# A change to a kernel

A Trainium2 kernel in Tile. Each change is traced through the code before it is run; then its result is given, and at the end why.

## The inputs

From the reference program:

~~~python
kernel_name = 'mk_conv_attn_hybrid_d2_conv_nchw128_12d5b2'
~~~

The reference program's inputs, by name, type and shape:

~~~text
x: float32 [4, 128, 64, 64]
L0_conv_ln_w: float32 [128]
L0_conv_ln_b: float32 [128]
L0_conv_lc_fc1_w: float32 [128, 1, 3, 3]
L0_conv_lc_fc1_b: float32 [128]
L0_conv_lc_ln_w: float32 [128]
L0_conv_lc_ln_b: float32 [128]
L0_conv_lc_fc2_w: float32 [128, 128]
L0_conv_lc_fc2_b: float32 [128]
L0_conv_in_proj_w: float32 [128, 32]
L0_conv_conv1d_w: float32 [64, 4]
L0_conv_conv1d_b: float32 [64]
L0_conv_x_proj_w: float32 [34, 64]
L0_conv_dt_proj_w: float32 [64, 2]
L0_conv_dt_proj_b: float32 [64]
L0_conv_A_log: float32 [64, 16]
L0_conv_D_skip: float32 [64]
L0_conv_out_proj_w: float32 [32, 64]
L0_conv_proj_w: float32 [128, 128]
L0_conv_proj_b: float32 [128]
L0_conv_skip_scale: float32 [1]
L1_attn_W_qkv: float32 [128, 384]
L1_attn_b_qkv: float32 [384]
L1_attn_W_proj: float32 [128, 128]
L1_attn_b_proj: float32 [128]
L1_ffn_router_w: float32 [128, 8]
L1_ffn_router_b: float32 [8]
L1_ffn_expert_w: float32 [8, 128, 128]
L1_ffn_expert_b: float32 [8, 128]
~~~

## The kernel

This version passes the check below. Lines that stand in the diff are not repeated here, as marked.

~~~python
from contextlib import ExitStack
import concourse.bass as bass
import concourse.tile as tile
from concourse import mybir
# ... lines 5 to 11 stand in the diff
AX = mybir.AxisListType
PSUM = bass.MemoryType.PSUM
DRAM = bass.MemoryType.DRAM
P = 128
C = 128
EPS = 1e-5
BLK = 512
NT = BLK // P
IMG = 64
ROWS = BLK // IMG
WP = IMG + 2
DI = 64
NST = 16
DH = 32
# ... lines 26 to 33 stand in the diff
    nc = tc.nc
    x, out = t["x"], t["out"]
    B, _, L = x.shape
    NB = L // BLK
    def pool(name, bufs=1, space=None):
        return ctx.enter_context(
            tc.tile_pool(name=name, bufs=bufs) if space is None
            else tc.tile_pool(name=name, bufs=bufs, space=space)
        )
    const = pool("const")
    small = pool("small", 4)
    lp = pool("lp", 2)
    ap = pool("ap", 2)
    psum = pool("psum", 2, PSUM)
    dram = pool("dram", 1, DRAM)
    def load(name, shape=None, src=None, once=False):
# ... lines 50 to 62 stand in the diff
    ones2, ones4 = (const.tile([P, P], F32R, name=f"ones{k}") for k in (2, 4))
    for o, k in ((ones2, 2), (ones4, 4)):
        nc.gpsimd.memset(o.bitcast(F32), 0.0)
        nc.gpsimd.memset(o[0:k, :].bitcast(F32), 1.0)
    nc.gpsimd.memset(ones4[0:2, :].bitcast(F32), 0.0)
    gmat = load("gmat")
    lnw, lnb, lcw, lcb = (load(k) for k in ("lnw", "lnb", "lcw", "lcb"))
    fc1b, fc2T, wconv = (load(k) for k in ("fc1b", "fc2T", "wconv"))
    inz, cb, dtb, dsk, sel = (load(k) for k in ("inz", "cb", "dtb", "dsk", "sel"))
    wbc = load("wbc")
    wout, projT = (load(k) for k in ("wout", "projT"))
    wq, wk, wv, bq, bk, wp = (load(k) for k in ("wq", "wk", "wv", "bq", "bk", "wp"))
    rw, ew = (load(k) for k in ("rw", "ew"))
    skip = load("skip", [P, 1], t["skip"].partition_broadcast(P))
    bv = load("bv", [P, C], t["bv"].partition_broadcast(P))
    rb = load("rb", [P, NE], t["rb"].partition_broadcast(P))
    def halves(hi, lo, src):
        nc.vector.tensor_copy(hi, src)
        nc.vector.tensor_sub(lo, src, hi.bitcast(F32))
    biases = const.tile([P, NE * C], F32R, name="biases")
    nc.gpsimd.memset(biases.bitcast(F32), 0.0)
    def bias_rows(name, r, at):
# ... lines 85 to 93 stand in the diff
                    out=biases[r + k : r + k + 1, at + a : at + a + m].bitcast(F32),
                    in_=hl[k].bitcast(F32),
                )
        return biases[:, at : at + n]
    eb = bias_rows("eb", 0, 0)
    fc2b, projb, bp = (bias_rows(k, 2, C * i) for i, k in enumerate(("fc2b", "projb", "bp")))
    inx = load("inx")
    cw = load("cw", once=True)
    nc.vector.tensor_mul(inx, inx, cw)
    amat = load("alog")
    nc.scalar.activation(amat, amat, AF.Exp)
# ... lines 105 to 111 stand in the diff
    nc.gpsimd.memset(zeros, 0.0)
    y0d = [dram.tile([C, WP * WP], F32, name=f"y0d{k}") for k in range(2)]
    xnd = [dram.tile([C, L + 3], F32, name=f"xnd{k}") for k in range(2)]
    for k in range(2):
        y = y0d[k].rearrange("p (r w) -> p r w", w=WP)
        for edge in (y[:, 0, :], y[:, WP - 1, :], y[:, :, 0], y[:, :, WP - 1]):
            nc.sync.dma_start(out=edge, in_=zeros)
        nc.sync.dma_start(out=xnd[k][:, 0:3], in_=zeros[:, 0:3])
    ones = const.tile([P, DH], F32, name="ones")
    nc.gpsimd.memset(ones, 1.0)
    vd = [
        [dram.tile([P, NT * NH, 2 * DH], F32, name=f"vd{k}_{i}") for i in range(NB)] for k in range(2)
    ]
    for v in vd[0] + vd[1]:
        nc.sync.dma_start(out=v[:, :, DH:], in_=ones[:, None, :].to_broadcast([P, NT * NH, DH]))
    class Ring:
        def __init__(self, tiles):
            self.tiles, self.at = tiles, 0
        def next(self):
            self.at += 1
            return self.tiles[(self.at - 1) % len(self.tiles)]
    vts = Ring([const.tile([P, NT, 2 * DH], F32, name=f"vt{k}") for k in range(11)])
    for v in vts.tiles:
        nc.gpsimd.memset(v[:, :, DH:], 1.0)
    shifts = Ring([const.tile([P, BLK], F32R, name=f"shift{k}") for k in range(2)])
# ... lines 137 to 161 stand in the diff
        for j in range(NT):
            nc.vector.bn_stats(out=st[:, j, :], in_=src[:, j, :])
        for j in range(NT):
            nc.vector.bn_aggr(out=mv[:, j, :], in_=st[:, j, :])
        rs = inv_sqrt(mv[:, :, 1], NT)
        mr = small.tile([P, NT], F32, name="mr")
        nc.vector.scalar_tensor_tensor(mr, mv[:, :, 0], -1.0, rs, ALU.mult, ALU.mult)
        for j in range(NT):
# ... lines 170 to 189 stand in the diff
            )
        n = len(lhs) - 1
# ... lines 192 to 234 stand in the diff
            nc.sync.dma_start(
# ... lines 236 to 244 stand in the diff
                nc.sync.dma_start(
                    out=c.rearrange("p r w -> p (r w)"),
                    in_=window(
                        y0D, 32 * g * WP * WP + WP * ROWS * i,
                        [[WP, 3], [WP * WP, 32], [1, ROWS * WP]],
                    ),
# ... lines 251 to 279 stand in the diff
                nc.sync.dma_start(
                    out=s, in_=window(
                        xnD, 32 * c * (L + 3) + i * BLK, [[1, 4], [L + 3, 32], [1, BLK]]
# ... lines 283 to 415 stand in the diff
                )
                d = dram.tile([NH, 2 * wide, DH, BLK], F32, name=f"{name}d", bufs=2 * NB)
                for k, a in enumerate((hi, lo)):
# ... lines 419 to 454 stand in the diff
            for kb in range(NB):
                k = ap.tile([P, BLK], F32R, name="k", bufs=9)
                nc.sync.dma_start(
                    out=k.bitcast(F32),
                    in_=m.kd[kb][h].rearrange("g d n -> (g d) n")[None].to_broadcast(
                        [2, 2 * DH, BLK]
# ... lines 461 to 467 stand in the diff
                vs.append(v)
            return ks, vs
        heads, queries, shift = {}, {}, {}
        ao = [dram.tile([P, NT, NH, DH], F32, name="aod", bufs=NB + 2) for _ in range(NB)]
        def row_max(h, qb):
            if qb == 0:
                heads[h] = stacks(h)
            q = ap.tile([P, BLK], F32R, name="q", bufs=3)
            nc.sync.dma_start(out=q.bitcast(F32), in_=m.qd[qb][h].rearrange("g d n -> (g d) n"))
            queries[h, qb] = q
# ... lines 478 to 484 stand in the diff
                    nc.vector.tensor_reduce(mx[:, j, kb : kb + 1], sc, AX.X, ALU.max)
                    yield
            neg = small.tile([P, NT], F32, name="neg")
# ... lines 488 to 494 stand in the diff
            ms = small.tile([2 * NT, P], F32, name="ms", bufs=2)
            nc.vector.tensor_copy(ms, ps[0 : 2 * NT, 0:P])
            s = shifts.next()
            nc.sync.dma_start(
                out=s[0:2, :].bitcast(F32).rearrange("a (j n) -> a j n", n=P), in_=ms
            )
            shift[h, qb] = s
# ... lines 502 to 513 stand in the diff
                )
                pT = ap.tile([P, BLK], F32, name="pT", bufs=4)
                nc.scalar.activation(pT, sc, AF.Exp, scale=ATT_SCALE)
                pTs.append((pT, vs[kb][:, j, :]))
                if k % 2:
                    for u in range(2):
                        pT, v = pTs[u]
                        nc.tensor.matmul(
                            av[64 * u : 64 * u + 64, :], lhsT=v, rhs=pT, start=k == 1, stop=k == n - 1
# ... lines 523 to 531 stand in the diff
            nc.vector.reciprocal(rden, sums[:, :, DH : DH + 1])
            ah = ap.tile([P, NT, DH], F32, name="ah", bufs=2)
            nc.vector.tensor_mul(ah, sums[:, :, 0:DH], rden.to_broadcast([P, NT, DH]))
            nc.sync.dma_start(out=ao[qb][:, :, h, :], in_=ah)
        def finished(qb):
# ... lines 537 to 555 stand in the diff
                    start=True, stop=True,
                )
            lg = routed("lg")
            nc.vector.tensor_add(
                lg, ps[:, 0 : NT * NE].rearrange("p (j e) -> p j e", e=NE),
                rb[:, None, :].to_broadcast(wide),
            )
            mx = routed("mxe", 1)
            nc.vector.tensor_reduce(mx, lg, AX.X, ALU.max)
            pr = routed("pr")
            nc.vector.tensor_sub(pr, lg, mx.to_broadcast(wide))
            nc.scalar.activation(pr, pr, AF.Exp)
            nc.vector.tensor_reduce(mx, pr, AX.X, ALU.add)
            nc.vector.reciprocal(mx, mx)
            nc.vector.tensor_mul(pr, pr, mx.to_broadcast(wide))
            revb = rev[:, None, :].to_broadcast(wide)
            def largest(src, tag):
                top, f, pick = routed(f"top{tag}", 1), routed(f"f{tag}", 1), routed(f"pick{tag}")
                nc.vector.tensor_reduce(top, src, AX.X, ALU.max)
                nc.vector.tensor_tensor(pick, src, top.to_broadcast(wide), ALU.is_equal)
                nc.vector.tensor_mul(pick, pick, revb)
                nc.vector.tensor_reduce(f, pick, AX.X, ALU.max)
                nc.vector.tensor_tensor(pick, pick, f.to_broadcast(wide), ALU.is_equal)
                return top, pick
            top1, pick1 = largest(pr, 1)
            rest = routed("rest")
            nc.vector.scalar_tensor_tensor(rest, pick1, -2.0, pr, ALU.mult, ALU.add)
            top2, pick2 = largest(rest, 2)
            nc.vector.tensor_add(pick1, pick1, pick2)
            nc.vector.tensor_mul(pr, pr, pick1)
# ... lines 586 to 596 stand in the diff
                        ex, lhsT=xf[:, j * P : (j + 1) * P], rhs=ewf[:, s], start=False, stop=True
                    )
                    for k in range(NE // 2):
                        e = NE // 2 * u + k
                        nc.vector.scalar_tensor_tensor(
# ... lines 602 to 636 stand in the diff
    c0 = {k[len("L0_conv_") :]: a for k, a in f.items() if k.startswith("L0_conv_")}
    def col(a):
        return a.reshape(-1, 1)
    def row(a):
        return a.reshape(1, -1)
    def twice(a):
        return np.concatenate([a, a])
    def zeros(*s):
        return np.zeros(s, np.float32)
    wconv = zeros(3, 32, NG, 3, 32)
    fc1 = c0["lc_fc1_w"].reshape(NG, 32, 3, 3)
    for k in range(32):
        wconv[:, k, :, :, k] = fc1[:, k].transpose(1, 0, 2)
    inx = np.concatenate([c0["in_proj_w"][:DI].T] * 4)
    inz = zeros(P, DI)
    inz[96:] = c0["in_proj_w"][DI:].T
    cw = np.repeat(c0["conv1d_w"].T, 32, axis=0)
    wout, wbc = zeros(2, DI, 2, 32), zeros(2, DI, 2, NST, 2)
    xdt, dtT = zeros(4, P), zeros(4, P)
    for c in range(2):
        d = slice(DI * c, DI * c + DI)
        wout[c, :, c] = c0["out_proj_w"].T
        wbc[c, :, c] = c0["x_proj_w"][2:].reshape(2, NST, DI).transpose(2, 1, 0)
        xdt[2 * c : 2 * c + 2, d] = c0["x_proj_w"][:2]
        dtT[2 * c : 2 * c + 2, d] = c0["dt_proj_w"].T
    alog = c0["A_log"].reshape(2, 4, 8, NST).transpose(3, 2, 1, 0).reshape(P, 4, 2)
    sel = zeros(NST, 8, 4, 32)
    for g in range(4):
        for k in range(8):
            sel[:, k, g, 8 * g + k] = 1.0
    w = f["L1_attn_W_qkv"].reshape(C, C, 3)
    bw = f["L1_attn_b_qkv"].reshape(C, 3)
    x = f["x"]
    laid = {
        "x": x.reshape(x.shape[0], C, -1),
        "gmat": np.kron(np.eye(C // 4), np.full((4, 4), 0.25)).astype(np.float32),
        "lnw": col(c0["ln_w"]), "lnb": col(c0["ln_b"]),
        "lcw": col(c0["lc_ln_w"]), "lcb": col(c0["lc_ln_b"]),
        "wconv": wconv.reshape(96, NG, 3, 32), "fc1b": col(c0["lc_fc1_b"]),
        "fc2T": c0["lc_fc2_w"].T, "fc2b": row(c0["lc_fc2_b"]),
        "inx": inx, "inz": inz, "cw": cw, "cb": col(twice(c0["conv1d_b"])),
        "xdt": xdt, "dtT": dtT, "dtb": col(twice(c0["dt_proj_b"])),
        "wbc": wbc.reshape(P, 64), "alog": alog, "sel": sel.reshape(P, 4, 32),
        "dsk": col(twice(c0["D_skip"])), "wout": wout.reshape(P, 64),
        "projT": c0["proj_w"].T, "projb": row(c0["proj_b"]), "skip": c0["skip_scale"],
        "wq": w[:, :, 0], "wk": w[:, :, 1], "wv": w[:, :, 2],
        "bq": col(bw[:, 0]), "bk": col(bw[:, 1]), "bv": bw[:, 2],
        "wp": f["L1_attn_W_proj"], "bp": row(f["L1_attn_b_proj"]),
        "rw": f["L1_ffn_router_w"], "rb": f["L1_ffn_router_b"],
        "ew": f["L1_ffn_expert_w"].transpose(1, 0, 2), "eb": row(f["L1_ffn_expert_b"]),
    }
    return {k: np.ascontiguousarray(a) for k, a in laid.items()}
def kernel(**inputs):
    import concourse.bacc as bacc
    from concourse.bass_utils import run_bass_kernel_spmd
    laid = _laid_out(inputs)
    nc = bacc.Bacc("TRN2", target_bir_lowering=False, num_devices=1)
    t = {
        k: nc.dram_tensor(f"in_{k}", a.shape, mybir.dt.from_np(a.dtype), kind="ExternalInput").ap()
        for k, a in laid.items()
    }
    t["out"] = nc.dram_tensor("out", laid["x"].shape, F32, kind="ExternalOutput").ap()
    with tile.TileContext(nc, schedule_with_timeline_sim=True) as tc:
        conv_mamba_attn_moe_kernel(tc, t)
    r = run_bass_kernel_spmd(nc, [{f"in_{k}": a for k, a in laid.items()}], core_ids=[0])
    return r.results[0]["out"].reshape(inputs["x"].shape)
~~~

## The check

Each version is built for the chip and then run in the instruction-level simulator with its race detector on. The run must end, and the outputs must be finite and agree with the reference within bounds. A version can fail by a data race, a semaphore race, a deadlock, NaN or inf, wrong values, a read of memory that it has not written, or a refusal by the build. The simulator fills memory that was never written with NaN and refuses most reads of bytes that still belong to an earlier tile. Tile gives a tile its slot at its first write; tiles of one tag take their slots in the order in which the code first writes them, while other ready work may be reordered; a deadlock over slots is found when the kernel is built.

## Change 1, to the kernel above

~~~diff
--- before.py
+++ after.py
@@ -5,7 +5,6 @@
 from concourse.masks import make_identity
 from concourse._compat import with_exitstack
 F32 = mybir.dt.float32
-I32 = mybir.dt.int32
 F32R = mybir.dt.float32r
 AF = mybir.ActivationFunctionType
 ALU = mybir.AluOpType
@@ -26,8 +25,9 @@
 NH = 4
 NE = 8
 NG = C // 32
-TMP = 9
-L0_STEPS = 520
+BANKS = {"sc1": 2, "sc2": 2, "av": 1, "y": 1, "wk": 1, "da": 1}
+L0_STEPS = 800
+LEAD = 10
 ATT_SCALE = 1.0 / (128.0**0.5)
 @with_exitstack
 def conv_mamba_attn_moe_kernel(ctx: ExitStack, tc: tile.TileContext, t: dict):
@@ -50,13 +50,15 @@
         src = t[name] if src is None else src
         shape = list(shape or src.shape)
         w = (
-            lp.tile(shape, F32, tag="tmp", name=f"w_{name}", bufs=TMP) if once
+            lp.tile(shape, F32, tag="tmpI", name=f"w_{name}", bufs=5) if once
             else const.tile(shape, F32, name=f"w_{name}")
         )
         nc.sync.dma_start(out=w, in_=src)
         return w
     ident = const.tile([P, P], F32, name="ident")
     make_identity(nc, ident)
+    mhalf = const.tile([P, NT], F32, name="mhalf")
+    nc.gpsimd.memset(mhalf, -0.5)
     rev = const.tile([P, NE], F32, name="rev")
     for e in range(NE):
         nc.gpsimd.memset(rev[:, e : e + 1], float(NE - e))
@@ -85,9 +87,9 @@
         n = t[name].shape[-1]
         for a in range(0, n, BLK):
             m = min(n - a, BLK)
-            row = lp.tile([1, BLK], F32, tag="tmp", name="row", bufs=TMP)[:, 0:m]
+            row = lp.tile([1, BLK], F32, tag="tmpI", name="row", bufs=5)[:, 0:m]
             nc.sync.dma_start(out=row, in_=t[name][:, a : a + m])
-            hl = [lp.tile([1, BLK], F32R, tag="tmp", name="hl", bufs=TMP)[:, 0:m] for _ in range(2)]
+            hl = [lp.tile([1, BLK], F32R, tag="tmpI", name="hl", bufs=5)[:, 0:m] for _ in range(2)]
             halves(*hl, row)
             for k in range(2):
                 nc.sync.dma_start(
@@ -105,7 +107,7 @@
     nc.vector.tensor_scalar_mul(amat, amat, -1.0)
     xdt, dtT = load("xdt", once=True), load("dtT", once=True)
     wdt = const.tile([P, P], F32, name="wdt")
-    pw = psum.tile([P, BLK], F32, tag="wk", name="pw")
+    pw = psum.tile([P, BLK], F32, tag="wk", name="pw", bufs=BANKS["wk"])
     nc.tensor.matmul(pw[:, 0:P], lhsT=xdt, rhs=dtT, start=True, stop=True)
     nc.vector.tensor_copy(wdt, pw[:, 0:P])
     zeros = const.tile([P, WP], F32, name="zeros")
@@ -137,25 +139,25 @@
     for s in shifts.tiles:
         nc.gpsimd.memset(s.bitcast(F32), 0.0)
     state = const.tile([P, 2, 4, 4], F32, name="state")
-    def work(name, shape=(P, BLK)):
-        return psum.tile(list(shape), F32, tag="wk", name=name)
-    def tmp(name, shape=(P, BLK), dt=F32, where=lp):
-        n = TMP if where is lp else 4
-        return where.tile(list(shape), dt, tag="tmp", name=name, bufs=n)
+    class Place:
+        def __init__(self, name, bufs, pool, bank="wk"):
+            self.name, self.bufs, self.pool, self.bank = name, bufs, pool, bank
+        def tmp(self, name, shape=(P, BLK), dt=F32):
+            return self.pool.tile(list(shape), dt, tag=f"tmp{self.name}", name=name, bufs=self.bufs)
+        def work(self, name, shape=(P, BLK)):
+            return bank(self.bank, name, shape)
+        def at(self, bank):
+            return Place(self.name, self.bufs, self.pool, bank)
+    def bank(tag, name, shape=(P, BLK)):
+        return psum.tile(list(shape), F32, tag=tag, name=name, bufs=BANKS[tag])
+    F, Lc, I, Cl = (Place(n, k, lp) for n, k in (("F", 2), ("L", 2), ("I", 5), ("C", 4)))
+    A = Place("A", 3, ap)
     def inv_sqrt(var, n):
-        v = small.tile([P, n], F32, name="v")
-        nc.vector.tensor_scalar_add(v, var, EPS)
         r = small.tile([P, n], F32, name="rs")
-        nc.vector.tensor_scalar(
-            r.bitcast(I32), v.bitcast(I32), -0.5, float(0x5F3759DF), ALU.mult, ALU.add
-        )
-        s = small.tile([P, n], F32, name="sq")
-        for _ in range(4):
-            nc.vector.tensor_mul(s, r, r)
-            nc.vector.scalar_tensor_tensor(s, s, -0.5, v, ALU.mult, ALU.mult)
-            nc.vector.scalar_tensor_tensor(r, s, 1.5, r, ALU.add, ALU.mult)
+        nc.vector.tensor_scalar_add(r, var, EPS)
+        nc.gpsimd.tensor_tensor(r, r, mhalf[:, 0:n], ALU.pow)
         return r
-    def normalised(src, where, dst=None):
+    def normalised(src, at, dst=None):
         dst = src if dst is None else dst
         st = small.tile([P, NT, 6], F32, name="st")
         mv = small.tile([P, NT, 2], F32, name="mv")
@@ -170,20 +172,21 @@
             nc.scalar.activation(
                 dst[:, j, :], src[:, j, :], AF.Identity, bias=mr[:, j : j + 1], scale=rs[:, j : j + 1]
             )
-        return transposed(dst)
-    def settled(ps, where):
-        xt = tmp("xt", (P, NT, C), where=where)
+        return transposed(dst, at)
+    def settled(ps, at):
+        xt = at.tmp("xt", (P, NT, C))
         nc.scalar.copy(xt, ps)
         return xt
-    def transposed(src):
-        ps = work("ps_t")
+    def transposed(src, at):
+        ps = at.work("ps_t")
         for j in range(NT):
             nc.tensor.transpose(ps[:, j * P : (j + 1) * P], src[:, j, :], ident)
         return ps
-    def by_token(src):
-        return transposed(src.rearrange("p (j q) -> p j q", q=P)).rearrange("p (j c) -> p j c", c=C)
-    def token_major(lhs, rhs, bias=None):
-        ps = work("ps_k", (P, NT, C))
+    def by_token(src, at):
+        ps = transposed(src.rearrange("p (j q) -> p j q", q=P), at)
+        return ps.rearrange("p (j c) -> p j c", c=C)
+    def token_major(at, lhs, rhs, bias=None):
+        ps = at.work("ps_k", (P, NT, C))
         if bias is not None:
             nc.tensor.matmul(
                 ps, lhsT=ones4, rhs=bias[:, None, :].to_broadcast([P, NT, C]), start=True, stop=False
@@ -192,43 +195,60 @@
         for j in range(NT):
             for i, (a, w) in enumerate(zip(lhs, rhs)):
                 nc.tensor.matmul(
-                    ps[:, j, :], lhsT=a(j), rhs=w, start=bias is None and i == 0,
-                    stop=i == n and (bias is None or j == NT - 1),
+                    ps[:, j, :], lhsT=a[:, j * P : (j + 1) * P], rhs=w,
+                    start=bias is None and i == 0, stop=i == n and (bias is None or j == NT - 1),
                 )
         return ps
-    def cols(a):
-        return lambda j: a[:, j * P : (j + 1) * P]
     def window(d, offset, dims):
         return bass.AP(tensor=d.tensor, offset=d.offset + offset, ap=dims)
+    def together(*streams):
+        left = [[0, n, g] for n, g in streams]
+        while left:
+            s = min(left, key=lambda s: (s[0] + 0.5) / s[1])
+            s[0] += 1
+            try:
+                next(s[2])
+            except StopIteration:
+                left.remove(s)
+                continue
+            yield
     class Image:
         pass
     def layer0(b, m):
         m.td, m.qd, m.kd = [], [], []
         y0D, xnD = y0d[b % 2], xnd[b % 2]
-        def xblk(i):
-            xb = tmp("xb")
+        y0b, res, prep, gates = {}, {}, {}, {}
+        fF, fL, fI, fC = (F.at("sc1"), Lc.at("sc2"), I, Cl.at("sc1")) if b == 0 else (F, Lc, I, Cl)
+        da_banks = ("da", "av") if b == 0 else ("da",)
+        def xblk(i, at):
+            xb = at.tmp("xb")
             nc.sync.dma_start(out=xb, in_=x[b][:, i * BLK : (i + 1) * BLK])
             return xb
-        gst = small.tile([P, NB, 6], F32, name="gst")
-        for i in range(NB):
-            nc.vector.bn_stats(out=gst[:, i, :], in_=xblk(i))
-        gmv = small.tile([P, 2], F32, name="gmv")
-        nc.vector.bn_aggr(out=gmv, in_=gst)
-        gps = work("gps")
-        nc.tensor.matmul(gps[:, 0:1], lhsT=gmat, rhs=gmv[:, 0:1], start=True, stop=True)
-        gm = small.tile([P, 1], F32, name="gm")
-        nc.vector.tensor_copy(gm, gps[:, 0:1])
-        gd = small.tile([P, 1], F32, name="gd")
-        nc.vector.tensor_sub(gd, gmv[:, 0:1], gm)
-        gv = small.tile([P, 1], F32, name="gv")
-        nc.vector.scalar_tensor_tensor(gv, gd, gd, gmv[:, 1:2], ALU.mult, ALU.add)
-        gps2 = work("gps2")
-        nc.tensor.matmul(gps2[:, 0:1], lhsT=gmat, rhs=gv, start=True, stop=True)
-        gr = inv_sqrt(gps2[:, 0:1], 1)
+        def groups():
+            gst = small.tile([P, NB, 6], F32, name="gst")
+            for i in range(NB):
+                nc.vector.bn_stats(out=gst[:, i, :], in_=xblk(i, fF))
+                yield
+            gmv = small.tile([P, 2], F32, name="gmv")
+            nc.vector.bn_aggr(out=gmv, in_=gst)
+            gps = fF.work("gps")
+            nc.tensor.matmul(gps[:, 0:1], lhsT=gmat, rhs=gmv[:, 0:1], start=True, stop=True)
+            m.gm = small.tile([P, 1], F32, name="gm")
+            nc.vector.tensor_copy(m.gm, gps[:, 0:1])
+            gd = small.tile([P, 1], F32, name="gd")
+            nc.vector.tensor_sub(gd, gmv[:, 0:1], m.gm)
+            gv = small.tile([P, 1], F32, name="gv")
+            nc.vector.scalar_tensor_tensor(gv, gd, gd, gmv[:, 1:2], ALU.mult, ALU.add)
+            gps2 = fF.work("gps2")
+            nc.tensor.matmul(gps2[:, 0:1], lhsT=gmat, rhs=gv, start=True, stop=True)
+            m.gr = inv_sqrt(gps2[:, 0:1], 1)
+            yield
         def first(i):
-            gn = xblk(i)
-            nc.vector.tensor_scalar(gn, gn, gm, gr, ALU.subtract, ALU.mult)
-            ps = normalised(settled(by_token(gn), lp), lp)
+            gn = xblk(i, fF)
+            nc.vector.tensor_scalar(gn, gn, m.gm, m.gr, ALU.subtract, ALU.mult)
+            xt = settled(by_token(gn, fF), fF)
+            yield
+            ps = normalised(xt, fF)
             y0 = lp.tile([P, BLK], F32, name="y0", bufs=3)
             nc.scalar.activation(y0, ps, AF.Identity, bias=lnb, scale=lnw)
             s = 1 + ROWS * i
@@ -236,9 +256,10 @@
                 out=y0D.rearrange("p (r w) -> p r w", w=WP)[:, s : s + ROWS, 1 : 1 + IMG],
                 in_=y0.rearrange("p (r w) -> p r w", w=IMG),
             )
-            return y0
-        def local(i, y0):
-            h = work("h", (P, ROWS, IMG))
+            y0b[i] = y0
+            yield
+        def local(i):
+            y0 = y0b.pop(i)
             cs = []
             for g in range(NG):
                 c = lp.tile([96, ROWS, WP], F32, tag="cs", name="cs", bufs=4)
@@ -251,29 +272,33 @@
                 )
                 cs.append(c)
             yield
+            h = fL.work("h", (P, ROWS, IMG))
             for dc in range(3):
                 for g in range(NG):
                     nc.tensor.matmul(
                         h[32 * g : 32 * g + 32], lhsT=wconv[:, g, dc, :],
                         rhs=cs[g][:, :, dc : dc + IMG], start=dc == 0, stop=dc == 2,
                     )
-            cm = tmp("cm")
+            cm = fL.tmp("cm")
             nc.scalar.activation(cm, h.rearrange("p r w -> p (r w)"), AF.Identity, bias=fc1b)
             yield
-            ps = normalised(settled(by_token(cm), lp), lp)
-            yield
-            g = tmp("g")
+            xt = settled(by_token(cm, fL), fL)
+            yield
+            ps = normalised(xt, fL)
+            g = fL.tmp("g")
             nc.scalar.activation(g, ps, AF.Gelu, bias=lcb, scale=lcw)
-            ps = token_major([cols(g), cols(y0)], [fc2T, ident], fc2b)
-            ps = normalised(settled(ps, lp), lp)
-            yield
-            xn = tmp("xn")
+            yield
+            xt = settled(token_major(fL, [g, y0], [fc2T, ident], fc2b), fL)
+            yield
+            ps = normalised(xt, fL)
+            xn = fL.tmp("xn")
             nc.scalar.activation(xn, ps, AF.Identity, bias=lnb, scale=lnw)
             nc.sync.dma_start(out=xnD[:, 3 + i * BLK : 3 + (i + 1) * BLK], in_=xn)
-            r = lp.tile([P, BLK], F32, name="r", bufs=3)
+            r = lp.tile([P, BLK], F32, name="r", bufs=4)
             nc.vector.scalar_tensor_tensor(r, xn, skip, y0, ALU.mult, ALU.add)
-            return r
-        def inputs(i):
+            res[i] = r
+            yield
+        def prepared(i):
             xs = []
             for c in range(4):
                 s = lp.tile([P, BLK], F32, tag="xs", name="xs", bufs=4)
@@ -283,133 +308,158 @@
                     ),
                 )
                 xs.append(s)
-            m_xin, m_zs = [], []
+            yield
+            xins, gate = [], []
             for p in range(2):
-                px = work("ps_x")
-                for c in range(2):
-                    nc.tensor.matmul(
-                        px[64 * c : 64 * c + 64], lhsT=inx, rhs=xs[2 * p + c], start=True, stop=True
-                    )
-                xin = lp.tile([P, BLK], F32, name="xin", bufs=4)
-                nc.scalar.activation(xin, px, AF.Silu, bias=cb)
-                pz = work("ps_z")
-                for c in range(2):
-                    nc.tensor.matmul(
-                        pz[64 * c : 64 * c + 64], lhsT=inz, rhs=xs[2 * p + c], start=True, stop=True
-                    )
-                zs = lp.tile([P, BLK], F32, name="zs", bufs=4)
-                nc.scalar.activation(zs, pz, AF.Silu)
-                yield
-                m_xin.append(xin)
-                m_zs.append(zs)
-            ps = work("ps_bc")
+                for w, lst, bias in ((inx, xins, cb), (inz, gate, 0.0)):
+                    ps = fI.work("ps_x")
+                    for c in range(2):
+                        nc.tensor.matmul(
+                            ps[64 * c : 64 * c + 64], lhsT=w, rhs=xs[2 * p + c], start=True, stop=True
+                        )
+                    a = lp.tile([P, BLK], F32, name="xin" if w is inx else "zs", bufs=4)
+                    nc.scalar.activation(a, ps, AF.Silu, bias=bias)
+                    lst.append(a)
+                    yield
+            ps = fI.work("ps_bc")
             for p in range(2):
                 nc.tensor.matmul(
-                    ps[64 * p : 64 * p + 64], lhsT=wbc, rhs=m_xin[p], start=True, stop=True
-                )
-            bcs = tmp("bcs")
+                    ps[64 * p : 64 * p + 64], lhsT=wbc, rhs=xins[p], start=True, stop=True
+                )
+            bcs = fI.tmp("bcs")
             nc.scalar.copy(bcs, ps)
             bcd = dram.tile([P, BLK], F32, name="bcd", bufs=3)
             nc.sync.dma_start(out=bcd, in_=bcs)
-            return m_xin, m_zs, bcd
-        def steps(xin):
-            ps = work("ps_dt")
-            nc.tensor.matmul(ps, lhsT=wdt, rhs=xin, start=True, stop=True)
-            e = tmp("e")
-            nc.scalar.activation(e, ps, AF.Abs, bias=dtb)
-            nc.scalar.activation(e, e, AF.Exp, scale=-1.0)
-            ln = tmp("ln")
-            nc.scalar.activation(ln, e, AF.Ln, bias=1.0)
-            delta = tmp("delta")
-            nc.vector.tensor_scalar(delta, ps, dtb, 0.0, ALU.add, ALU.max)
-            yield
-            lost = tmp("lost")
-            nc.vector.tensor_scalar(lost, e, 1.0, -1.0, ALU.add, ALU.add)
-            nc.gpsimd.tensor_sub(lost, e, lost)
-            nc.gpsimd.tensor_add(ln, ln, lost)
-            nc.gpsimd.tensor_add(delta, delta, ln)
-            du = tmp("du")
-            nc.gpsimd.tensor_mul(du, delta, xin)
-            res = []
-            for k, a in enumerate((delta, du)):
-                d = dram.tile([32, 4, BLK], F32, name=f"dd{k}", bufs=4)
-                nc.sync.dma_start(out=d.rearrange("r q n -> q r n"), in_=a)
-                res.append(d)
-            return res
-        def mixed(i, p, xin, zs, bcd, dd, ud):
-            y = psum.tile([P, BLK], F32, name="y", bufs=1)
-            bc = []
-            for c in range(2):
-                bc.append(lp.tile([P, 2, BLK], F32, name="bc", bufs=3))
+            yield
+            prep[i] = []
+            for p in range(2):
+                xin = xins[p]
+                ps = fI.work("ps_dt")
+                nc.tensor.matmul(ps, lhsT=wdt, rhs=xin, start=True, stop=True)
+                e = fI.tmp("e")
+                nc.scalar.activation(e, ps, AF.Abs, bias=dtb)
+                delta = fI.tmp("delta")
+                nc.vector.tensor_scalar(delta, ps, dtb, 0.0, ALU.add, ALU.max)
+                nc.scalar.activation(e, e, AF.Exp, scale=-1.0)
+                ln = fI.tmp("ln")
+                nc.scalar.activation(ln, e, AF.Ln, bias=1.0)
+                lost = fI.tmp("lost")
+                nc.vector.tensor_scalar(lost, e, 1.0, -1.0, ALU.add, ALU.add)
+                yield
+                nc.gpsimd.tensor_sub(lost, e, lost)
+                nc.gpsimd.tensor_add(ln, ln, lost)
+                nc.gpsimd.tensor_add(delta, delta, ln)
+                nc.gpsimd.tensor_mul(e, delta, xin)
+                ds = []
+                for k, a in enumerate((delta, e)):
+                    d = dram.tile([32, 4, BLK], F32, name=f"dd{k}", bufs=4)
+                    nc.sync.dma_start(out=d.rearrange("r q n -> q r n"), in_=a)
+                    ds.append(d)
+                prep[i].append((xin, gate[p], bcd, ds))
+                yield
+        def mixed(i):
+            quads = [(p, g) for p in range(2) for g in range(4)]
+            tiles, bcs, gates[i] = {}, {}, []
+            def loaded(p, g):
+                _, _, bcd, ds = prep[i][p]
+                if g == 0:
+                    bcs[p] = []
+                    for c in range(2):
+                        bc = lp.tile([P, 2, BLK], F32, name="bc", bufs=3)
+                        nc.sync.dma_start(
+                            out=bc.rearrange("p a n -> p (a n)"), in_=window(
+                                bcd, (64 * p + 32 * c) * BLK, [[2 * BLK, NST], [0, 8], [1, 2 * BLK]]
+                            ),
+                        )
+                        bcs[p].append(bc)
+                uq = lp.tile([P, 4, BLK], F32, name="uq", bufs=2)
+                dq = [lp.tile([P, 2, BLK], F32, name="dq", bufs=3) for _ in range(2)]
+                tiles[p, g] = uq, dq
+                at = 8 * g * 4 * BLK
                 nc.sync.dma_start(
-                    out=bc[c].rearrange("p a n -> p (a n)"),
-                    in_=window(
-                        bcd, (64 * p + 32 * c) * BLK, [[2 * BLK, NST], [0, 8], [1, 2 * BLK]]
-                    ),
-                )
-            for g in range(4):
-                dq = lp.tile([P, 4, BLK], F32, name="dq", bufs=2)
-                uq = lp.tile([P, 4, BLK], F32, name="uq", bufs=2)
-                for q, d in ((dq, dd), (uq, ud)):
+                    out=uq.rearrange("p q n -> p (q n)"),
+                    in_=window(ds[1], at, [[0, NST], [4 * BLK, 8], [1, 4 * BLK]]),
+                )
+                for c in range(2):
                     nc.sync.dma_start(
-                        out=q.rearrange("p q n -> p (q n)"),
-                        in_=window(d, 8 * g * 4 * BLK, [[0, NST], [4 * BLK, 8], [1, 4 * BLK]]),
+                        out=dq[c].rearrange("p q n -> p (q n)"),
+                        in_=window(
+                            ds[0], at + 2 * c * BLK, [[0, NST], [4 * BLK, 8], [1, 2 * BLK]]
+                        ),
                     )
+            def times(p, g, k):
+                uq = tiles[p, g][0]
                 for c in range(2):
                     u = uq[:, 2 * c : 2 * c + 2, :]
-                    nc.gpsimd.tensor_mul(u, u, bc[c][:, 0, None, :].to_broadcast([P, 2, BLK]))
-                    for hf in range(2):
-                        q = 2 * c + hf
-                        da = work("da")
-                        nc.scalar.activation(
-                            da, dq[:, q, :], AF.Exp, scale=amat[:, g, hf : hf + 1]
-                        )
-                        nc.vector.tensor_tensor_scan(
-                            out=uq[:, q, :], data0=da, data1=uq[:, q, :],
-                            initial=0.0 if i == 0 else state[:, p, g, q : q + 1],
-                            op0=ALU.mult, op1=ALU.add,
-                        )
-                        yield
+                    nc.gpsimd.tensor_mul(u, u, bcs[p][c][:, k, None, :].to_broadcast([P, 2, BLK]))
+            loaded(*quads[0])
+            yield
+            times(*quads[0], 0)
+            yield
+            for k, (p, g) in enumerate(quads):
+                if k + 1 < len(quads):
+                    loaded(*quads[k + 1])
+                    yield
+                    times(*quads[k + 1], 0)
+                    yield
+                uq, dq = tiles[p, g]
+                if g == 0:
+                    y = bank("y", "y")
+                for q in range(4):
+                    da = bank(da_banks[q % len(da_banks)], "da")
+                    nc.scalar.activation(
+                        da, dq[q // 2][:, q % 2, :], AF.Exp, scale=amat[:, g, q % 2 : q % 2 + 1]
+                    )
+                    nc.vector.tensor_tensor_scan(
+                        out=uq[:, q, :], data0=da, data1=uq[:, q, :],
+                        initial=0.0 if i == 0 else state[:, p, g, q : q + 1],
+                        op0=ALU.mult, op1=ALU.add,
+                    )
+                    yield
                 if i < NB - 1:
                     nc.vector.tensor_copy(state[:, p, g, :], uq[:, :, BLK - 1])
-                for c in range(2):
-                    u = uq[:, 2 * c : 2 * c + 2, :]
-                    nc.gpsimd.tensor_mul(u, u, bc[c][:, 1, None, :].to_broadcast([P, 2, BLK]))
+                times(p, g, 1)
+                yield
                 for q in range(4):
                     nc.tensor.matmul(
                         y[32 * q : 32 * q + 32], lhsT=sel[:, g, :], rhs=uq[:, q, :],
                         start=g == 0, stop=g == 3,
                     )
+                if g == 3:
+                    xin, zs, _, _ = prep[i][p]
+                    nc.vector.scalar_tensor_tensor(xin, xin, dsk, y, ALU.mult, ALU.add)
+                    nc.gpsimd.tensor_mul(zs, xin, zs)
+                    gates[i].append(zs)
                 yield
-            nc.vector.scalar_tensor_tensor(xin, xin, dsk, y, ALU.mult, ALU.add)
-            nc.gpsimd.tensor_mul(zs, xin, zs)
-            return zs
-        def closed(i, gated, r):
-            o = work("o")
+        def closed(i):
+            gated, r = gates.pop(i), res.pop(i)
+            o = fC.work("o")
             for p in range(2):
                 nc.tensor.matmul(
                     o[64 * p : 64 * p + 64], lhsT=wout, rhs=gated[p], start=True, stop=True
                 )
-            cm = tmp("cm")
+            cm = fC.tmp("cm")
             nc.vector.tensor_add(cm, o, r)
             yield
-            ps = normalised(settled(by_token(cm), lp), lp)
-            yield
-            f = tmp("f")
+            xt = settled(by_token(cm, fC), fC)
+            yield
+            ps = normalised(xt, fC)
+            f = fC.tmp("f")
             nc.scalar.activation(f, ps, AF.Identity, bias=lnb, scale=lnw)
-            xb = xblk(i)
-            ps = token_major([cols(f), cols(xb)], [projT, ident], projb)
-            tr = settled(ps, lp)
+            yield
+            xb = xblk(i, fC)
+            tr = settled(token_major(fC, [f, xb], [projT, ident], projb), fC)
             td = dram.tile([P, NT * C], F32, name="td", bufs=2 * NB)
             nc.sync.dma_start(out=td, in_=tr.rearrange("p j c -> p (j c)"))
             m.td.append(td)
-            xa = tmp("xa")
-            nc.scalar.copy(xa, normalised(tr, lp, tmp("xt", (P, NT, C))))
+            yield
+            xa = fC.tmp("xa")
+            nc.scalar.copy(xa, normalised(tr, fC, fC.tmp("xt", (P, NT, C))))
             yield
             for name, w, bias, lst, wide in (("q", wq, bq, m.qd, 2), ("k", wk, bk, m.kd, 1)):
-                ps = work(f"ps_{name}")
+                ps = fC.work(f"ps_{name}")
                 nc.tensor.matmul(ps, lhsT=w, rhs=xa, start=True, stop=True)
-                hi, lo = tmp("hi", dt=F32R), tmp("lo", dt=F32R)
+                hi, lo = fC.tmp("hi", dt=F32R), fC.tmp("lo", dt=F32R)
                 nc.scalar.activation(hi, ps, AF.Identity, bias=bias)
                 nc.vector.scalar_tensor_tensor(
                     lo, ps, bias, hi.bitcast(F32), ALU.add, ALU.subtract
@@ -419,36 +469,22 @@
                     for w_ in range(wide):
                         nc.sync.dma_start(out=d[:, wide * k + w_], in_=a.bitcast(F32))
                 lst.append(d)
-            yield
-            ps = token_major([cols(xa)], [wv])
-            vs = tmp("vs", (P, NT, C))
-            nc.vector.tensor_add(vs, ps, bv[:, None, :].to_broadcast([P, NT, C]))
+                yield
+            vs = fC.tmp("vs", (P, NT, C))
+            nc.vector.tensor_add(
+                vs, token_major(fC, [xa], [wv]), bv[:, None, :].to_broadcast([P, NT, C])
+            )
             nc.sync.dma_start(
                 out=vd[b % 2][i][:, :, 0:DH], in_=vs.rearrange("p j (h d) -> p (j h) d", d=DH)
             )
-        y0b, res, prep = {}, {}, {}
-        def prepare(i):
-            xin, zs, bcd = yield from inputs(i)
-            prep[i] = []
-            for p in range(2):
-                prep[i].append((xin[p], zs[p], bcd, *(yield from steps(xin[p]))))
-        y0b[0] = first(0)
-        yield
-        y0b[1] = first(1)
-        yield
-        res[0] = yield from local(0, y0b[0])
-        yield from prepare(0)
-        for i in range(NB):
-            if i + 2 < NB:
-                y0b[i + 2] = first(i + 2)
-                yield
-            if i + 1 < NB:
-                res[i + 1] = yield from local(i + 1, y0b[i + 1])
-                yield from prepare(i + 1)
-            gated = []
-            for p in range(2):
-                gated.append((yield from mixed(i, p, *prep[i][p])))
-            yield from closed(i, gated, res[i])
+            yield
+        yield from groups()
+        for s in range(NB + 4):
+            yield from together(*[
+                (n, f(s - k)) for k, (n, f) in enumerate(
+                    ((2, first), (6, local), (10, prepared), (75, mixed), (8, closed))
+                ) if 0 <= s - k < NB
+            ])
     def layer1(b, m):
         def stacks(h):
             ks, vs = [], []
@@ -461,7 +497,7 @@
                     ),
                 )
                 ks.append(k)
-                v = ap.tile([P, NT, 2 * DH], F32, name="v", bufs=10)
+                v = ap.tile([P, NT, 2 * DH], F32, name="v", bufs=9)
                 nc.sync.dma_start(
                     out=v, in_=vd[b % 2][kb].rearrange("p (j h) d -> p j h d", h=NH)[:, :, h, :]
                 )
@@ -478,7 +514,7 @@
             mx = small.tile([P, NT, NB], F32, name="mx")
             for kb in range(NB):
                 for j in range(NT):
-                    sc = psum.tile([P, BLK], F32, name="sc1")
+                    sc = bank("sc1", "sc1")
                     nc.tensor.matmul(
                         sc, lhsT=q[:, j * P : (j + 1) * P], rhs=heads[h][0][kb], start=True, stop=True
                     )
@@ -488,7 +524,7 @@
             nc.vector.tensor_reduce(neg, mx, AX.X, ALU.max, negate=True)
             nh = small.tile([P, 2, NT], F32R, name="nh")
             halves(nh[:, 0, :], nh[:, 1, :], neg)
-            ps = work("ps_m")
+            ps = A.work("ps_m")
             nc.tensor.transpose(
                 ps[0 : 2 * NT, 0:P], nh.bitcast(F32).rearrange("p a j -> p (a j)"), ident
             )
@@ -502,12 +538,12 @@
         def attended(h, qb):
             ks, vs = heads[h]
             q, s = queries.pop((h, qb)), shift.pop((h, qb))
-            av = psum.tile([P, BLK], F32, name="av", bufs=1)
+            av = bank("av", "av")
             n = NB * NT
             pTs = []
             for k in range(n):
                 kb, j = divmod(k, NT)
-                sc = psum.tile([P, BLK], F32, name="sc2")
+                sc = bank("sc2", "sc2")
                 nc.tensor.matmul(sc, lhsT=ones2, rhs=s, start=True, stop=False)
                 nc.tensor.matmul(
                     sc, lhsT=ks[kb][:, j * P : (j + 1) * P], rhs=q, start=False, stop=True
@@ -523,9 +559,9 @@
                         )
                     pTs = []
                 yield
-            avs = tmp("avs", where=ap)
+            avs = A.tmp("avs")
             nc.scalar.copy(avs, av)
-            ps = by_token(avs).rearrange("p j (u d) -> p j d u", u=2)
+            ps = by_token(avs, A).rearrange("p j (u d) -> p j d u", u=2)
             sums = ap.tile([P, NT, 2 * DH], F32, name="sums", bufs=2)
             nc.vector.tensor_reduce(sums, ps, AX.X, ALU.add)
             rden = small.tile([P, NT, 1], F32, name="rden")
@@ -537,19 +573,19 @@
             wide = [P, NT, NE]
             def routed(name, last=NE):
                 return small.tile([P, NT, last], F32, name=name, bufs=2)
-            aT = tmp("aT", where=ap)
-            a = tmp("a", (P, NT, C), where=ap)
+            a = A.tmp("a", (P, NT, C))
             nc.sync.dma_start(
                 out=a.rearrange("p j c -> p (j c)"), in_=ao[qb].rearrange("p j h d -> p (j h d)")
             )
-            nc.scalar.copy(aT, transposed(a))
-            ps = token_major([cols(aT)], [wp], bp)
+            aT = A.tmp("aT")
+            nc.scalar.copy(aT, transposed(a, A))
+            ps = token_major(A, [aT], [wp], bp)
             tt = ap.tile([P, NT, C], F32, name="tt", bufs=2)
             nc.sync.dma_start(out=tt.rearrange("p j c -> p (j c)"), in_=m.td[qb])
             nc.vector.tensor_add(tt, ps, tt)
-            xf = ap.tile([P, BLK], F32, name="xf", bufs=2)
-            nc.scalar.copy(xf, normalised(tt, ap, tmp("xt", (P, NT, C), where=ap)))
-            ps = work("ps_r")
+            xf = ap.tile([P, BLK], F32, name="xf", bufs=1)
+            nc.scalar.copy(xf, normalised(tt, A, A.tmp("xt", (P, NT, C))))
+            ps = A.work("ps_r")
             for j in range(NT):
                 nc.tensor.matmul(
                     ps[:, j * NE : (j + 1) * NE], lhsT=xf[:, j * P : (j + 1) * P], rhs=rw,
@@ -586,11 +622,12 @@
             nc.vector.tensor_add(top1, top1, top2)
             nc.vector.reciprocal(top1, top1)
             nc.vector.tensor_mul(pr, pr, top1.to_broadcast(wide))
+            yield
             ewf = ew.rearrange("p e c -> p (e c)")
             for j in range(NT):
                 acc = tt[:, j, :]
                 for u in range(2):
-                    ex = work("ex")
+                    ex = A.work("ex")
                     s = slice(u * BLK, (u + 1) * BLK)
                     nc.tensor.matmul(ex, lhsT=ones2, rhs=eb[:, s], start=True, stop=False)
                     nc.tensor.matmul(
@@ -602,35 +639,44 @@
                             acc, ex[:, k * C : (k + 1) * C], pr[:, j, e : e + 1], acc,
                             ALU.mult, ALU.add,
                         )
-            res = tmp("res", where=ap)
-            nc.scalar.copy(res, transposed(tt))
+                    yield
+            res = A.tmp("res")
+            nc.scalar.copy(res, transposed(tt, A))
             nc.sync.dma_start(out=out[b][:, qb * BLK : (qb + 1) * BLK], in_=res)
+            yield
         order = [(h, qb) for h in range(NH) for qb in range(NB)]
         def ahead():
             for s in order:
                 yield from row_max(*s)
         maxes = ahead()
-        for _ in range(NB * NT + 10):
+        for _ in range(NB * NT + LEAD):
             next(maxes, None)
+        tail = iter(())
         for h, qb in order:
-            for _ in attended(h, qb):
+            for k, _ in enumerate(attended(h, qb)):
                 next(maxes, None)
+                if k % 3 == 2:
+                    next(tail, None)
                 yield
+            for _ in tail:
+                pass
             if h == NH - 1:
-                finished(qb)
+                tail = finished(qb)
+        for _ in tail:
+            yield
     images = [Image() for _ in range(B)]
     for _ in layer0(0, images[0]):
         pass
     for b in range(B):
         nxt = layer0(b + 1, images[b + 1]) if b + 1 < B else iter(())
-        due = 0.0
+        due, done = 0.0, 0
         for _ in layer1(b, images[b]):
             due += L0_STEPS
             while due >= NH * NB * NB * NT:
                 due -= NH * NB * NB * NT
-                next(nxt, None)
+                done += next(nxt, 1) is None
         for _ in nxt:
-            pass
+            done += 1
 def _laid_out(i):
     import numpy as np
     f = {k: np.asarray(a) for k, a in i.items()}
~~~

### Trace

1. Hunks in order.
 - `I32` and `TMP` go; `BANKS`, `L0_STEPS = 800` and `LEAD = 10` come in.
 - `load(once)` and `bias_rows` move to tag `tmpI` (5 bufs). New const `mhalf` is [P, NT]. `pw` takes tag `wk` with 1 buf.
 - `Place`/`bank` give tags `tmpF` 2, `tmpL` 2, `tmpI` 5, `tmpC` 4, `tmpA` 3. PSUM tags are sc1, sc2, av, y, wk, da.
 - `inv_sqrt` becomes a GpSimd `pow`.
 - `token_major` slices its operands itself. `together` interleaves generators.
 - `layer0` becomes the stages groups, first, local, prepared, mixed, closed. `r` goes 3→4; `dq` becomes two half tiles from 3 bufs.
 - `layer1`: `v` 10→9, `xf` 2→1, `finished` becomes a generator run as `tail`.

2. PSUM. `BANKS` sums to 2+2+1+1+1+1 = 8 tiles of [128, 512] fp32, which is 2 KiB per partition each. There are eight banks, so it fits exactly.

3. SBUF growth. lp temporaries go 9→13 (+8 KiB), `r` +2 KiB, `dq` 2×8 to 3×4 KiB (−4). ap temporaries change by −2, `v` by −1, `xf` by −2. The net is about +1 KiB. The growth is small.

4. `inv_sqrt`: `nc.vector.tensor_scalar_add(r, var, EPS)` may read PSUM (`gps2`) on VectorE. `nc.gpsimd.tensor_tensor(r, r, mhalf[:, 0:n], ALU.pow)` touches SBUF only, so the Trainium skill's bar on GpSimd in PSUM is respected. `mhalf` is memset before any use. Whether GpSimd offers `pow` the Trainium skill does not say; nothing printed contradicts it.

5. Is a slot cycle possible on `wk` with one buffer? Each `work` tile in `prepared`, `closed`, `row_max`, `attended` and `finished` has its readers before the next `work` call in its generator and before the next `yield`. For example `ps_dt` is read by Abs and by `delta`, then dropped. No two overlap in code order, so this closes.

6. Do the temporaries fit? `tmpF`: `gn`, `xt`, at most two live. `tmpL`: `cm`, `xt`, then `g`, `xt`, `xn`, at most two. `tmpI`: `bcs`, `e`, `delta`, `ln`, `lost`, five. `tmpC`: `f`, `xb`, `tr`, then `tr`, `xt`, `xa`, then `xa`, `hi`, `lo`; the second `lo` waits for DMAs issued earlier in the code. `tmpA`: `a`, `aT`, `xt` are all consumed before the first yield of `finished`. This closes.

7. `bc` has 3 bufs, and `loaded(1, 0)` at k=3 makes four live while `times(0, 3, 1)` still needs `bcs[0]`. Is that a cycle? The fourth `bc` waits for that multiply, which depends on `uq`/`dq` of (0,3) and on earlier `da` tiles, never on the fourth `bc`. Other ready work may be reordered, so it proceeds. `dq` has the same form: `dq(k+1)[1]` waits for the exps of quad k, already supplied. No cycle.

8. `zs` has 4 bufs, but at step s it is held by `mixed(s-3)` (2) and `closed(s-4)` (2), and made by `prepared(s-2)` (2). In `together` the closed stage takes its first turn at 0.5/8 = 0.0625 and releases `gated` there. The first `zs` comes at prepared's third turn, 2.5/10 = 0.25. So four are live. `r`: s−1 through s−4 gives four. Both close.

9. Layer 1: `k` and `v` have 9 bufs for 8 blocks, if L = 64·64 = 4096 and NB = 8. The maxima run 42 steps ahead, so `stacks(h+1)` starts during `attended(h, 6)`. Its tile 1 waits for `attended(h, 7)` on block 0. That attention needs `sc2`, `av` and a shift already produced, not `sc1` or later `wk` tiles. It closes. `xf` with 1 buf: `for _ in tail: pass` drains the old `finished` before the new one is created.

10. DRAM order between `first` and `local`. `first(i)` writes `y0D` rows `s : s + ROWS` with `s = 1 + ROWS * i`, so rows 8i+1 to 8i+8. `local(i)` reads from offset `WP * ROWS * i` with `[[WP, 3], [WP * WP, 32], [1, ROWS * WP]]`. For the third row shift this is rows 8i+2 to 8i+9. Row 8i+9 belongs to block i+1, so the read needs `first(i+1)` to have been emitted. The removed driver met that: `first(0)`, `first(1)`, then `local(0)`, and `first(i + 2)` before `local(i + 1)`.

11. Does the new driver meet it? Stage k runs `f(s - k)`, so step s holds `first(s)` and `local(s-1)`: the writer of the halo row shares the step with its reader. For s=1 the keys are first 0.5/2 = 0.25 and local 0.5/6 = 0.083. `min` picks `local(0)`, whose first segment issues all four `cs` DMAs and then yields. `local` runs again at 0.25 at the earliest. `first(1)` emits its `y0` DMA only in its second segment, at 1.5/2 = 0.75.

12. Who else wrote row 9 of `y0d[0]` by then? The setup writes only `y[:, 0, :]`, `y[:, WP - 1, :]` and columns 0 and WP−1. Block 0 wrote rows 1 to 8. Columns 1 to 64 of row 9 are unwritten. Could tracked dependencies put the DMA after `first(1)`? No: the write comes later in the code, so tracking makes it wait for the read.

13. A middle trip, s=4: `mixed` and `prepared` take turns first, but `local(3)` at 0.083 still precedes `first(4)` at 0.75, so row 33 is missing as well. On the last trip with a `local`, s=8, `local(7)` needs row 65, the zero edge, which is fine. Seven of eight blocks of the first image are affected.

14. Consequence. The fresh DRAM tile holds NaN there. `cs` carries it into the `wconv` matmul, then into `h`, `cm` and the bn statistics of the tokens of the block's last image row. `xn` then carries it through the recurrence into everything downstream.

15. Remaining DRAM reads. `prepared(i)` reads `xnD` columns i·512 to i·512+514, all written by `local(i)` and `local(i-1)` at earlier steps. `mixed` reads `bcd` and `dd` one step after they are made. `closed` is one step later still. These are in order.

16. Weighing. Space, banks and slots close, so the build should finish. The one certain fault is the halo row read before its writer, on every schedule. It is a read of never-written DRAM, but the tile is partly written and a DMA merely copies the fill, so the forecast is that it appears as NaN in the first convolution; a report as an unwritten read is the nearest alternative.

Verdict before the run: it produces NaN or inf (chance of passing: 4 in 100).

### Result

The version produced NaN or inf.

~~~text
NonfiniteError: y0d0_210 has 2048 nan elements, 4.040404040404041%
~~~

## Trying a fix

Steps 11 and 12 found this fault. In `y0d0_210`, 2048 is 32 channels times 64 columns, the missing halo row; 4.0404% makes the read 50688 elements, 3 · 32 · 528, one `cs` load. The repair must put `first(i + 1)` a whole step before `local(i)`.

~~~diff
--- before.py
+++ after.py
@@ -480,8 +480,8 @@
             yield
         yield from groups()
-        for s in range(NB + 4):
+        for s in range(NB + 5):
             yield from together(*[
-                (n, f(s - k)) for k, (n, f) in enumerate(
-                    ((2, first), (6, local), (10, prepared), (75, mixed), (8, closed))
+                (n, f(s - k)) for k, n, f in (
+                    (0, 2, first), (2, 6, local), (3, 10, prepared), (4, 75, mixed), (5, 8, closed)
                 ) if 0 <= s - k < NB
             ])
~~~

`local(s - 2)` now follows `first(s - 1)` by a full step, and `NB + 5` steps let `closed` reach the last block. `y0` then has blocks s, s−1 and s−2 live, exactly its 3 bufs. The gaps from `local` to `closed` are unchanged, so `r` and `zs` stay at four, and no allocation grows. The remaining risk is a fault that the NaN hid, such as in the GpSimd `pow` or the interleaved slots. Chance of passing: 83 in 100.

The patched version passed the check.

The run confirms that the order of store and read was the fault, and the patch cures it; it was not run on a chip. "a whole step before `local(i)`" is more than a repair must supply: the store of `first(i + 1)` has only to be emitted before the `cs` loads. The forecast's "`r` and `zs` stay at four" holds for `zs`; at most three `r` are live. In the patched driver `first` and `local` of neighbouring blocks no longer share a step, and the loop makes one trip more; the later stages still share steps as before.

## Why change 1 failed

Tile tracks dependencies in the order of the code: it orders a later write after an earlier read, so the read keeps the old bytes, and no schedule can move it behind the store. The removed driver was protected by emitting `first(1)` before `local(0)` and `first(i + 2)` before `local(i + 1)`.

A chip would be harmed too: seven of eight blocks would convolve whatever the DRAM row held (not run).

The trace in hindsight. Steps 10 to 12 decided it. Step 15 says that columns i·512 to i·512+514 were "all written by `local(i)` and `local(i-1)`"; for i = 0, columns 0 to 2 come from the setup DMA into `xnd[k][:, 0:3]`. Step 16 says it "appears as NaN in the first convolution"; the check stopped earlier, at the source of the `cs` DMA. Step 4 left `pow` on GpSimd open; the patched version keeps that line, so build and simulator accept it. Step 8 says that for `r` "s−1 through s−4 gives four"; `closed` reads block s−4's `r` at 0.0625 and `local` makes block s−1's in its sixth segment at 5.5/6 = 0.917, so at most three are live, and four bufs suffice. Step 14's spread downstream was not run. The trace named no second fault, and the run showed none.

To carry over. When sequential stages are turned into interleaved generators, check every read of what another stage or block stores, a halo read above all, against the turn in which that store is emitted, because dependency tracking cannot move a read after a write that the code emits later.
